# A change to a kernel

A Trainium2 kernel in raw Bass. Each change is traced through the code before it is run; then its result is given, and at the end why.

## The inputs

The reference program's inputs, by name, type and shape:

~~~text
dense_ctx: float32 [512, 16]
ids: int32 [512, 64]
tbl_0: float32 [1000, 16]
tbl_1: float32 [1250, 16]
tbl_2: float32 [125000, 16]
tbl_3: float32 [12500, 16]
tbl_4: float32 [1250, 16]
tbl_5: float32 [1250, 16]
tbl_6: float32 [1250, 16]
tbl_7: float32 [12500, 16]
tbl_8: float32 [125000, 16]
tbl_9: float32 [1000, 16]
tbl_10: float32 [12500, 16]
tbl_11: float32 [1250, 16]
tbl_12: float32 [12500, 16]
tbl_13: float32 [12500, 16]
tbl_14: float32 [125000, 16]
tbl_15: float32 [125000, 16]
tbl_16: float32 [12500, 16]
tbl_17: float32 [1250, 16]
tbl_18: float32 [125000, 16]
tbl_19: float32 [1250, 16]
tbl_20: float32 [1250, 16]
tbl_21: float32 [1000, 16]
tbl_22: float32 [12500, 16]
tbl_23: float32 [125000, 16]
tbl_24: float32 [1250, 16]
tbl_25: float32 [1000, 16]
tbl_26: float32 [12500, 16]
tbl_27: float32 [1000, 16]
tbl_28: float32 [12500, 16]
tbl_29: float32 [12500, 16]
tbl_30: float32 [125000, 16]
tbl_31: float32 [1000, 16]
tbl_32: float32 [12500, 16]
tbl_33: float32 [125000, 16]
tbl_34: float32 [12500, 16]
tbl_35: float32 [1250, 16]
tbl_36: float32 [125000, 16]
tbl_37: float32 [1250, 16]
tbl_38: float32 [12500, 16]
tbl_39: float32 [1000, 16]
tbl_40: float32 [12500, 16]
tbl_41: float32 [1250, 16]
tbl_42: float32 [1000, 16]
tbl_43: float32 [125000, 16]
tbl_44: float32 [125000, 16]
tbl_45: float32 [1000, 16]
tbl_46: float32 [125000, 16]
tbl_47: float32 [1250, 16]
tbl_48: float32 [1250, 16]
tbl_49: float32 [1000, 16]
tbl_50: float32 [1000, 16]
tbl_51: float32 [125000, 16]
tbl_52: float32 [1250, 16]
tbl_53: float32 [1000, 16]
tbl_54: float32 [1000, 16]
tbl_55: float32 [1250, 16]
tbl_56: float32 [125000, 16]
tbl_57: float32 [1000, 16]
tbl_58: float32 [1000, 16]
tbl_59: float32 [1000, 16]
tbl_60: float32 [1000, 16]
tbl_61: float32 [1000, 16]
tbl_62: float32 [1250, 16]
tbl_63: float32 [1250, 16]
W_top1: float32 [400, 512]
b_top1: float32 [512]
W_top2: float32 [512, 256]
b_top2: float32 [256]
W_top3: float32 [256, 1]
L0_rec_W0: float32 [4096, 128]
L0_rec_W1: float32 [8192, 128]
L0_rec_W2: float32 [8192, 128]
~~~

## The kernel

This version passes the check below. Parts that the changes do not touch are left out, as marked.

~~~python
from contextlib import ExitStack
import concourse.bass as bass
from concourse import mybir
F32 = mybir.dt.float32
F32R = mybir.dt.float32r
I32 = mybir.dt.int32
U32 = mybir.dt.uint32
ALU = mybir.AluOpType
ACT = mybir.ActivationFunctionType
AX_X = mybir.AxisListType.X
P = 128
FIELDS, DIM, BATCH = 64, 16, 512
NF = 128
CH = 512
SAMPLES = CH // DIM
CHUNKS = BATCH * DIM // CH
PER_BLOCK = P // SAMPLES
BLOCKS = CHUNKS // PER_BLOCK
XA, RB = 8, 16
N_X = FIELDS // XA
N_Y = FIELDS // RB
N_H = NF // RB
PAIR = 2
SUB = CH // P
SUB_B = P // DIM
HALF_B = SUB_B // 2
RING = 4
PROD = 4
HI = 3
RAW_AT = (3, 7)
LAG = 2
W2_I, W2_SLOTS = 4, 2
HIDDEN1, HIDDEN2, DENSE = 512, 256, 16
LAYER1_EARLY = 6
L1_A = [(1, c, a, c) for c in range(LAYER1_EARLY) for a in range(0, N_X, PAIR)]
L0 = [(0, c, a, c) for c in range(N_Y) for a in range(0, 2 * c + 2, PAIR)]
L0_MID = [(l, c, a, j + LAYER1_EARLY) for l, c, a, j in L0]
L1_B = [(1, c, a, c + N_Y) for c in range(LAYER1_EARLY, N_H) for a in range(0, N_X, PAIR)]
GROUPS = L1_A + L0_MID + L1_B
GROUPS_LAST = L1_A + [(1, c, a, c) for c in range(LAYER1_EARLY, N_H) for a in range(0, N_X, PAIR)]
N_G, N_R = len(GROUPS), N_Y + N_H
L0_END = len(L1_A) + len(L0)
W0_TILES = [(c, a) for c in range(N_Y) for a in range(2 * c + 2)]
KINDS = [("pool", "dve", "pool", "raw" if c in RAW_AT else "dve") for c in range(N_H)]
def kind_of(group):
    layer, c, a, _ = group
    return KINDS[c][a // PAIR] if layer else "raw"
def places(groups, *kinds):
    return [g for g, x in enumerate(groups) if kind_of(x) in kinds]
def split_places(groups):
    return places(groups, "pool", "dve")
N_SPLIT, N_POOL, N_DVE = (len(places(GROUPS, *k)) for k in (("pool", "dve"), ("pool",), ("dve",)))
W1_SPLIT = {(c, a + i): n for n, (c, a, i) in enumerate(
    (c, a, i) for c in range(N_H) for a in range(0, N_X, PAIR) if KINDS[c][a // PAIR] != "raw" for i in range(PAIR))}
W1_RAW = {(c, a + i): n for n, (c, a, i) in enumerate(
    (c, a, i) for c in range(N_H) for a in range(0, N_X, PAIR) if KINDS[c][a // PAIR] == "raw" for i in range(PAIR))}
XCOL_AT = 0
XT_AT = (1, 2, 3, 4)
H2T_AT = 6
G_AT = (9, 13)
F_LOADS = FIELDS // W2_I
F_AT = tuple(16 + 3 * k // 2 for k in range(F_LOADS))
X_LOADS_AT = 5
RHS_LEAD = 8
NEXT_H_AT = L0_END + 4
def first_of(groups, g):
    return g == 0 or groups[g - 1][3] != groups[g][3]
def first_place(groups, j):
    return next(g for g, x in enumerate(groups) if x[3] == j)
def groups_before(t, g):
    return t * N_G + (len(L0) + g)
def rhs_before(t, j):
    return t * N_R + (N_Y + j)
def prod_slot(q, g):
    return (len(L0) + N_G * (q + 1) + g) % PROD
assert PER_BLOCK * N_G % PROD == 0
def back(groups, start, g, depth, *kinds):
    here = places(groups, *kinds)
    ahead = L0 if start else GROUPS
    there = [x - len(ahead) for x in places(ahead, *kinds)]
    every = there + here
    at = every.index(g) - depth
    return every[at] if at >= 0 else None
def side_before(bt, q):
    if q < 0:
        return 4
    return bt * 21 + (5 + 4 * q + (4 if q > 2 else 0))
def build(nc, ins, out):
    with ExitStack() as ctx:
        def sb(name, shape, dt=F32):
            return ctx.enter_context(nc.sbuf_tensor(f"{name}_sb", shape, dt))
        def psum(name, shape):
            return ctx.enter_context(nc.psum_tensor(name, shape, F32))
        def sem(name):
            return ctx.enter_context(nc.semaphore(name))
        x_dram = nc.dram_tensor("x_scratch", [FIELDS, CHUNKS * CH], F32, kind="Internal").ap()
        h1_dram = nc.dram_tensor("h1_scratch", [NF, CHUNKS * CH], F32, kind="Internal").ap()
        ident = sb("ident", [P, P])
        mask = sb("mask", [P, HALF_B])
        w0 = sb("w0", [P, len(W0_TILES), NF])
        w1_raw = sb("w1_raw", [P, len(W1_RAW), NF])
        w1_hi = sb("w1_hi", [P, len(W1_SPLIT), NF], F32R)
        w1_lo = sb("w1_lo", [P, len(W1_SPLIT), NF], F32R)
        w2 = sb("w2", [P, W2_SLOTS, W2_I, NF])
        ids = sb("ids", [P, BLOCKS, FIELDS], I32)
        ids_now = sb("ids_now", [P, FIELDS], I32)
        rows = sb("rows", [P, FIELDS, DIM])
        xt = sb("xt", [FIELDS, P, DIM])
        x_tiles = sb("x_tiles", [P, 2, N_X, CH])
        rhs_ring = sb("rhs_ring", [P, RING, CH])
        hi = sb("hi", [P, HI, PAIR, CH], F32R)
# ... lines 112 to 122 left out
        w0_back = x_tiles[:, 1].rearrange("p a n -> p (a n)")[:, 0:len(W0_TILES) * NF]
        w1_whole = gsum[:].rearrange("p i b -> p (i b)")[:, 0:len(W1_SPLIT) * NF]
        w1_hi_flat = w1_hi[:].rearrange("p k n -> p (k n)")
        w1_lo_flat = w1_lo[:].rearrange("p k n -> p (k n)")
# ... lines 127 to 139 left out
        side = psum("side", [P, 2, CH])
        ids_loaded = sem("ids_loaded")
        consts_loaded = sem("consts_loaded")
        w0_loaded = sem("w0_loaded")
        w0_summed = sem("w0_summed")
        w1_loaded = sem("w1_loaded")
        w1_hi_ready = sem("w1_hi_ready")
        w1_lo_ready = sem("w1_lo_ready")
        w2_loaded = [sem(f"w2_loaded{k}") for k in range(W2_SLOTS)]
        w2_free = sem("w2_free")
        top_loaded = sem("top_loaded")
        ids_copied = sem("ids_copied")
        rows_gathered = sem("rows_gathered")
        x_stored = sem("x_stored")
        x_loaded = [sem(f"x_loaded{k}") for k in range(2)]
        rhs_loaded = [sem(f"rhs_loaded{k}") for k in range(RING)]
        rhs_ready = sem("rhs_ready")
        prod_ready = sem("prod_ready")
# ... lines 158 to 164 left out
        side_filled = sem("side_filled")
        side_copied = sem("side_copied")
# ... lines 167 to 171 left out
        pe_passed = sem("pe_passed")
        pool_passed = sem("pool_passed")
        block = ctx.enter_context(nc.Block())
        def each_chunk(eng, chunk):
            chunk(0, -1, 0)
            with eng.Fori(0, BLOCKS - 1) as bt:
                for q in range(PER_BLOCK):
                    chunk(bt, q, bt * PER_BLOCK + (q + 1))
            for q in range(PER_BLOCK - 1):
                chunk(BLOCKS - 1, q, (BLOCKS - 1) * PER_BLOCK + q + 1)
        def is_last(t):
            return isinstance(t, int) and t == CHUNKS - 1
        def groups_of(t):
            return GROUPS_LAST if is_last(t) else GROUPS
        def makes_xt(bt, q):
            return q == 2 and not (isinstance(bt, int) and bt == BLOCKS - 1)
        def wait_lo(eng, kind, t, index):
            if kind == "pool":
                eng.wait_ge(lo_pool_ready, t * N_POOL + (index + 1))
            else:
                eng.wait_ge(lo_dve_ready, t * N_DVE + (index + 1))
        @block.sync
        def _(sp):
            def load_x(t, par):
                cols = bass.ds(t * CH, CH)
                for a in range(N_X):
                    src = x_dram[a * XA:(a + 1) * XA, cols].unsqueeze(1).to_broadcast([XA, RB, CH])
                    sp.dma_start(x_tiles[:, par, a, :], src).then_inc(x_loaded[par], 16)
            def load_rhs(slot, src):
                rep = src.unsqueeze(0).to_broadcast([XA, RB, CH])
                sp.dma_start(rhs_ring[:, slot, :], rep).then_inc(rhs_loaded[slot], 16)
            sp.dma_start(ids[:], ins["ids"].rearrange("(t p) f -> p t f", p=P)).then_inc(ids_loaded, 16)
            sp.dma_start(ident[:], ins["identity"]).then_inc(consts_loaded, 16)
            sp.dma_start(mask[:], ins["sample_mask"]).then_inc(consts_loaded, 16)
            sp.dma_start(w0[:], ins["w0_tiles"][0]).then_inc(w0_loaded, 16)
            sp.dma_start(w0_back, ins["w0_tiles"][1].rearrange("p t n -> p (t n)")).then_inc(w0_loaded, 16)
            sp.dma_start(w1_whole, ins["w1_split"]).then_inc(w1_loaded, 16)
            sp.dma_start(w1_raw[:], ins["w1_raw"]).then_inc(w1_loaded, 16)
            sp.wait_ge(x_stored, 16)
            load_x(0, 0)
            for c in range(N_Y):
                load_rhs(c % RING, x_dram[c * RB:(c + 1) * RB, 0:CH])
            def w2_load(bt, k):
                sp.wait_ge(w2_free, bt * F_LOADS + (k + 1))
                sp.dma_start(w2[:, k % W2_SLOTS], ins["w2_rows"][:, k * W2_I:(k + 1) * W2_I, :]).then_inc(
                    w2_loaded[k % W2_SLOTS], 16)
            def load_place(q, t, j, last=False):
                if not (q < 0 and N_Y + j < RING):
                    sp.wait_ge(rhs_ready, rhs_before(t, j - (RING - 1)))
                layer, c = next((x[0], x[1]) for x in (GROUPS_LAST if last else GROUPS) if x[3] == j)
                source, cols = (h1_dram, bass.ds(t * CH, CH)) if layer else (x_dram, bass.ds(t * CH + CH, CH))
                load_rhs((N_Y + j) % RING, source[c * RB:(c + 1) * RB, cols])
            def first_places(t, q):
                sp.wait_ge(h1_stored, t * 16 + 16)
                for j in range(2):
                    load_place(q, t, j)
            first_places(0, -1)
            def chunk(bt, q, t):
                last = is_last(t)
                w2_done = 0
                for g in range(len(groups_of(t))):
                    if g == X_LOADS_AT:
                        sp.wait_ge(prod_ready, groups_before(t, 0))
                        if q < 0:
                            sp.wait_ge(w0_summed, 1)
                        if q == 2 and not last:
                            sp.wait_ge(x_stored, bt * 16 + 32)
                        if not last:
                            load_x(t + 1, q % 2)
                        else:
                            for dst, src in (
                                (wt1[:, 0:3, :], ins["W_top1"][0:3 * P, :].rearrange("(k p) n -> p k n", p=P)),
                                (wt1[0:DENSE, 3, :], ins["W_top1"][3 * P:3 * P + DENSE, :]),
                                (wt2, ins["W_top2"].rearrange("(k p) n -> p k n", p=P)),
                                (wt3, ins["w_top3_cols"]), (bt1, ins["b_top1_cols"]),
                                (bt2, ins["b_top2_cols"]), (dense, ins["dense_rows"]),
                            ):
                                sp.dma_start(dst, src).then_inc(top_loaded, 16)
                    for j in range(2, N_H if last else N_R):
                        if g == max(first_place(groups_of(t), j) - RHS_LEAD, 0):
                            load_place(q, t, j, last)
                    while q == 3 and w2_done < F_LOADS and F_AT[max(w2_done - W2_SLOTS, 0)] < g:
                        w2_load(bt, w2_done)
                        w2_done += 1
                    if g == NEXT_H_AT and not last:
                        first_places(t + 1, (q + 1) % PER_BLOCK)
                for k in range(w2_done, F_LOADS if q == 3 else 0):
                    w2_load(bt, k)
            each_chunk(sp, chunk)
            for k in range(F_LOADS):
                w2_load(BLOCKS - 1, k)
            sp.wait_ge(hid_copied, 7)
            sp.dma_start(out.rearrange("b o -> o b"), y).then_inc(y_stored, 16)
            sp.wait_ge(y_stored, 16)
        @block.gpsimd
        def _(pool):
            def gather(bt, part):
                if part == 0:
                    if not isinstance(bt, int) or bt > 0:
                        pool.wait_ge(rows_gathered, bt * (16 * FIELDS))
                    pool.tensor_copy(ids_now[:], ids[:, bass.ds(bt, 1), :].rearrange("p o f -> p (o f)")).then_inc(ids_copied, 1)
                    pool.wait_ge(ids_copied, bt + 1)
                    pool.sem_inc(pool_passed, 1)
                for f in range(part * FIELDS // 4, (part + 1) * FIELDS // 4):
                    pool.indirect_dma_start(
                        rows[:, f, :], None, ins[f"tbl_{f}"],
                        bass.IndirectOffsetOnAxis(ap=ids_now[:, f:f + 1].bitcast(U32), axis=0),
                    ).then_inc(rows_gathered, 16)
            def diagonal(bt, q, half):
                for s in range(2 * half, 2 * half + 2):
                    src = xcol[:, q % 2, s, :].unsqueeze(1).to_broadcast([P, HALF_B, FIELDS])
                    on = mask[:].unsqueeze(2).to_broadcast([P, HALF_B, FIELDS])
                    pool.tensor_tensor(xdiag[:, s % 2], src, on, ALU.mult).then_inc(xdiag_ready, 1)
            def chunk(bt, q, t, to_gather=None):
                groups = groups_of(t)
                before = side_before(bt, q)
                g_uses = before + (6 if makes_xt(bt, q) else 2)
                for g, x in enumerate(groups):
                    if g == 0 and q >= 0:
                        pool.wait_ge(side_copied, before)
                        diagonal(bt, q, 0)
                    if g == G_AT[0] + 1 and q >= 0:
                        pool.wait_ge(side_filled, g_uses + 1)
                        diagonal(bt, q, 1)
                    if g == len(L1_A) and to_gather:
                        if to_gather[1] == 0:
                            pool.wait_ge(side_copied, before + 5)
                        gather(*to_gather)
                    if kind_of(x) == "pool":
                        subtract(groups, q, t, g)
            def subtract(groups, q, t, g):
                e, slot = split_places(groups).index(g), prod_slot(q, g)
                pool.wait_ge(hi_ready, t * N_SPLIT + (e + 1))
                pool.tensor_tensor(lo[:, slot], prod[:, slot], hi[:, e % HI].bitcast(F32),
                                   ALU.subtract).then_inc(lo_pool_ready, 1)
            pool.wait_ge(ids_loaded, 16)
            for part in range(4):
                gather(0, part)
            pool.wait_ge(consts_loaded, 32)
            pool.wait_ge(side_copied, 4)
            gather(1, 0)
            chunk(0, -1, 0, (1, 1))
            chunk(0, 0, 1, (1, 2))
            chunk(0, 1, 2, (1, 3))
            with pool.Fori(0, BLOCKS - 2) as bt:
                for part in range(4):
                    here = (bt, part + 2) if part < 2 else (bt + 1, part - 2)
                    chunk(*here, bt * PER_BLOCK + (3 + part), (bt + 2, part))
            for t in range(PER_BLOCK * (BLOCKS - 2) + 3, CHUNKS):
                chunk((t - 1) // PER_BLOCK, (t - 1) % PER_BLOCK, t)
            pool.wait_ge(side_copied, side_before(BLOCKS - 1, 2) + 4)
            diagonal(BLOCKS - 1, 3, 0)
            pool.wait_ge(side_filled, side_before(BLOCKS - 1, 2) + 4 + 2)
            diagonal(BLOCKS - 1, 3, 1)
        @block.vector
        def _(dve):
            dve.wait_ge(w0_loaded, 32)
            w0_flat = w0[:].rearrange("p t n -> p (t n)")
            dve.tensor_tensor(w0_flat, w0_flat, w0_back, ALU.add).then_inc(w0_summed, 1)
            dve.wait_ge(w1_hi_ready, 1)
            dve.tensor_tensor(w1_lo_flat, w1_whole, w1_hi_flat.bitcast(F32), ALU.subtract).then_inc(w1_lo_ready, 1)
            def operands(par, a, bank):
                return x_tiles[:, par, a:a + PAIR, :], rhs[:, bank:bank + 1, :].to_broadcast([P, PAIR, CH])
            def sum_over_d(layer, src, t):
                dve.tensor_reduce(
                    z[:, layer, bass.ds(t * SAMPLES, SAMPLES)], src[:].rearrange("p (b d) -> p b d", d=DIM),
                    AX_X, ALU.add).then_inc(z_summed, 1)
            for g, (_, c, a, j) in enumerate(L0):
                if first_of(L0, g):
                    dve.wait_ge(rhs_ready, j + 1)
                if g == 0:
                    dve.wait_ge(x_loaded[0], 16 * N_X)
                if g >= PROD:
                    dve.wait_ge(prod_used, g - (PROD - 1))
                dve.tensor_tensor(prod[:, g % PROD], *operands(0, a, j % 2), ALU.mult).then_inc(prod_ready, 1)
            dve.wait_ge(h1_copied, 1)
            sum_over_d(0, h1, 0)
            def product(groups, bt, q, t, g):
                layer, c, a, j = groups[g]
                kind = kind_of(groups[g])
                if first_of(groups, g):
                    dve.wait_ge(rhs_ready, rhs_before(t, j) + 1)
                if layer == 0 and g == len(L1_A):
                    dve.wait_ge(x_loaded[q % 2], 16 * N_X if q < 0 else bt * (32 * N_X) + 16 * N_X * (2 + q // 2))
                par = (q + 1) % 2 if layer else q % 2
                if kind == "dve":
                    d = places(groups, "dve").index(g)
                    if q >= 0 or d > 0:
                        dve.wait_ge(lo_dve_ready, t * N_DVE + d)
                    dve.tensor_tensor(prod_ps[:], *operands(par, a, j % 2), ALU.mult).then_inc(prod_ready, 1)
                    return
                wait_slot(t, g)
# ... lines 364 to 366 left out
            def subtract(groups, q, t, g):
                e = split_places(groups).index(g)
                dve.wait_ge(hi_ready, t * N_SPLIT + (e + 1))
                wait_slot(t, g)
                dve.tensor_tensor(lo[:, prod_slot(q, g)], prod_ps[:], hi[:, e % HI].bitcast(F32),
                                  ALU.subtract).then_inc(lo_dve_ready, 1)
            def chunk(bt, q, t):
                last = is_last(t)
                groups = groups_of(t)
                for g in range(len(groups)):
                    if g == 8 and q >= 0:
                        dve.wait_ge(h2_copied, t)
                        sum_over_d(1, h2, t - 1)
                    if g == L0_END + 3 and not last:
                        dve.wait_ge(h1_copied, t + 2)
                        sum_over_d(0, h1, t + 1)
                    product(groups, bt, q, t, g)
                    if g > 0 and kind_of(groups[g - 1]) == "dve":
                        subtract(groups, q, t, g - 1)
# ... lines 386 to 389 left out
        def _(act):
            def copy_rhs(slot, bank, loads, free):
                act.wait_ge(rhs_loaded[slot], loads)
                if free is not None:
                    act.wait_ge(prod_ready, free)
                act.activation(rhs[:, bank, :], rhs_ring[:, slot, :], ACT.Copy).then_inc(rhs_ready, 1)
            def copy_xt(k, before):
                act.wait_ge(side_filled, before + 1)
                dst = xt[:, :, 4 * k:4 * k + 4].rearrange("f b d -> f d b")
                act.activation(dst, side[0:FIELDS, 0, :].rearrange("f (d b) -> f d b", d=4), ACT.Copy).then_inc(side_copied, 1)
            def store_xt(bt, before):
                act.wait_ge(side_copied, before)
                act.dma_start(x_dram[:, bass.ds(bt * (P * DIM), P * DIM)], xt[:].rearrange("f b d -> f (b d)")).then_inc(x_stored, 16)
            def copy_h1(t, bank):
                first = isinstance(t, int) and t == 0
                act.wait_ge(prod_used, len(L0) if first else groups_before(t, L0_END - N_G))
                if not first:
                    act.wait_ge(h1_stored, t * 16)
                    act.wait_ge(z_summed, 1 if isinstance(t, int) and t == 1 else t * 2 - 2)
                act.activation(h1[:], acc[:, bank, :], ACT.Copy).then_inc(h1_copied, 1)
                act.wait_ge(h1_copied, t + 1)
                act.dma_start(h1_dram[:, bass.ds(t * CH, CH)], h1[:]).then_inc(h1_stored, 16)
# ... lines 412 to 414 left out
            def copy_h2t(before):
                act.wait_ge(side_filled, before + 1)
                act.activation(h2t[:].rearrange("p s n -> p (s n)"), side[:, 0, :], ACT.Copy).then_inc(side_copied, 1)
# ... lines 418 to 429 left out
            def round_hi(groups, q, t, g):
# ... lines 431 to 437 left out
                else:
                    src = prod[:, prod_slot(q, g)]
                act.activation(hi[:, e % HI], src, ACT.Copy).then_inc(hi_ready, 1)
            act.wait_ge(w1_loaded, 32)
            act.activation(w1_hi_flat, w1_whole, ACT.Copy).then_inc(w1_hi_ready, 1)
            for k in range(4):
                copy_xt(k, k)
            store_xt(0, 4)
            for c in range(N_Y):
                copy_rhs(c % RING, c % 2, 16, None if c < 2 else sum(1 for x in L0 if x[3] <= c - 2))
            copy_h1(0, 0)
            def chunk(bt, q, t):
                last = is_last(t)
                groups = groups_of(t)
                before = side_before(bt, q)
                def copy(j):
                    if j < 2:
                        done = -(N_X // PAIR) if j == 0 else 0
                    else:
                        done = sum(1 for x in groups if x[3] <= j - 2)
                    slot = (N_Y + j) % RING
                    loads = t * (16 * N_R // RING) + 16 * ((N_Y + j) // RING + 1)
                    copy_rhs(slot, j % 2, loads, groups_before(t, done))
                def side_work(g, before):
                    if g == XCOL_AT:
                        if q >= 0:
                            copy_h2(t - 1, q % 2)
                        act.wait_ge(side_filled, before + 1)
                        act.activation(xcol[:, (q + 1) % 2], side[:, 0, 0:SUB * FIELDS].rearrange("p (s f) -> p s f", s=SUB),
                                       ACT.Copy).then_inc(side_copied, 1)
                        before = before + 1
                    if g in XT_AT and makes_xt(bt, q):
                        if g == XT_AT[0]:
                            act.wait_ge(x_stored, bt * 16 + 16)
                        copy_xt(XT_AT.index(g), before)
                        before = before + 1
                        if g == XT_AT[-1]:
                            store_xt(bt + 1, before)
                    if q >= 0 and g == H2T_AT:
                        copy_h2t(before)
                        before = before + 1
                    if q >= 0 and g in G_AT:
                        copy_g(q, G_AT.index(g), before)
                        before = before + 1
                    if g == L0_END and not last:
                        copy_h1(t + 1, q % 2)
                    return before
                for g in range(len(groups)):
                    j = groups[g][3]
                    if first_of(groups, g):
                        if j == 0:
                            copy(0)
                        if j + 1 <= groups[-1][3]:
                            copy(j + 1)
                    if kind_of(groups[g]) != "raw":
                        round_hi(groups, q, t, g)
                    if g >= LAG:
                        before = side_work(g - LAG, before)
                for g in range(len(groups) - LAG, len(groups)):
                    before = side_work(g, before)
                if q == 3:
                    copy_z3(bt, before)
# ... lines 500 to 513 left out
            act.wait_ge(hid_done, 7)
            act.activation(y, side[0:1, 0, :], ACT.Copy).then_inc(hid_copied, 1)
        @block.tensor
        def _(pe):
            def side_free(before):
                pe.wait_ge(side_copied, before)
                pe.sem_inc(pe_passed, 1)
            def turn_xt(k, bt, before):
                if k == 0:
                    pe.wait_ge(rows_gathered, bt * (16 * FIELDS) + 16 * FIELDS)
                    pe.sem_inc(pe_passed, 1)
                if not isinstance(before, int) or before > 0:
                    side_free(before)
                for d in range(4):
                    last = pe.transpose(side[0:FIELDS, 0, d * P:(d + 1) * P], rows[:, :, 4 * k + d], ident[:])
                last.then_inc(side_filled, 1)
            def layer0(g, n, slot, bank):
                _, c, a, _ = L0[g]
                pe.wait_ge(prod_ready, n + 1)
                for i in range(PAIR):
                    mm = pe.matmul(acc[:, bank, :], w0[:, W0_TILES.index((c, a + i)), :], prod[:, slot, i, :],
                                   start=g == 0 and i == 0, stop=g == len(L0) - 1 and i == PAIR - 1,
                                   skip_group_check=True)
                mm.then_inc(prod_used, 1)
# ... lines 538 to 578 left out
            def contract_w2(bt, k, before):
                if k == 0:
                    pe.wait_ge(side_copied, before)
                pe.wait_ge(w2_loaded[k % W2_SLOTS], bt * (16 * F_LOADS // W2_SLOTS) + 16 * (k // W2_SLOTS + 1))
                for i in range(W2_I):
                    mm = pe.matmul(side[:, 0, 0:P], w2[:, k % W2_SLOTS, i, :], gsum[:, k * W2_I + i, :],
                                   start=k == 0 and i == 0, stop=k == F_LOADS - 1 and i == W2_I - 1,
                                   skip_group_check=True)
                mm.then_inc(w2_free, 1)
                if k == F_LOADS - 1:
                    pe.drain().then_inc(side_filled, 1)
            pe.sem_inc(w2_free, W2_SLOTS)
            pe.wait_ge(consts_loaded, 32)
            for k in range(4):
                turn_xt(k, 0, k)
            pe.wait_ge(w0_summed, 1)
            for g in range(len(L0)):
                layer0(g, g, g % PROD, 0)
            pe.wait_ge(w1_lo_ready, 1)
            def chunk(bt, q, t):
                groups = groups_of(t)
                before = side_before(bt, q)
                loads = 0
                for g, (layer, c, a, j) in enumerate(groups):
                    if g == 0:
                        pe.wait_ge(h1_copied, t + 1)
                    if g == XCOL_AT:
                        side_free(before)
                        for s in range(SUB):
                            xs = xt[:, (q + 1) % 4 * SAMPLES + s * SUB_B:(q + 1) % 4 * SAMPLES + (s + 1) * SUB_B, :]
                            mm = pe.transpose(side[:, 0, s * FIELDS:(s + 1) * FIELDS], xs.rearrange("f b d -> f (b d)"),
                                              ident[0:FIELDS, 0:FIELDS])
                        mm.then_inc(side_filled, 1)
                        before = before + 1
                    if g in XT_AT and makes_xt(bt, q):
                        turn_xt(XT_AT.index(g), bt + 1, before)
                        before = before + 1
                    if q >= 0 and g == H2T_AT:
                        pe.wait_ge(h2_copied, t)
                        turn_h2(before)
                        before = before + 1
                    if q >= 0 and g in G_AT:
                        form_g(bt, q, G_AT.index(g), before)
                        before = before + 1
                    if q == 3 and g in F_AT:
                        contract_w2(bt, loads, before)
                        loads += 1
                    if layer == 0:
                        layer0(g - len(L1_A), groups_before(t, g), prod_slot(q, g), q % 2)
                    else:
                        layer1(groups, q, t, g)
            each_chunk(pe, chunk)
            pe.wait_ge(h2_copied, CHUNKS)
            tail = side_before(BLOCKS - 1, 2) + 4
            turn_h2(tail)
# ... lines 634 to 656 left out
def kernel(**inputs):
    import numpy as np
    import concourse.bacc as bacc
    from concourse.bass_utils import run_bass_kernel_spmd
    f = {k: np.ascontiguousarray(np.asarray(v)) for k, v in inputs.items()}
    arrays = {f"tbl_{i}": f[f"tbl_{i}"] for i in range(FIELDS)}
    arrays["ids"] = f["ids"]
    for name in ("W_top1", "W_top2"):
        arrays[name] = f[name]
    pairs0 = f["L0_rec_W0"].reshape(FIELDS, FIELDS, NF)
# ... lines 667 to 672 left out
    arrays["w0_tiles"] = np.ascontiguousarray(np.stack([np.stack(there, 1), np.stack(back, 1)]))
    pairs1 = f["L0_rec_W1"].reshape(N_X, XA, N_H, RB, NF)
    w1_tiles = pairs1.transpose(1, 3, 2, 0, 4).reshape(P, N_H, N_X, NF)
    arrays["w1_split"] = np.ascontiguousarray(np.concatenate([w1_tiles[:, c, a] for c, a in W1_SPLIT], 1))
    arrays["w1_raw"] = np.ascontiguousarray(np.stack([w1_tiles[:, c, a] for c, a in W1_RAW], 1))
# ... lines 678 to 683 left out
    arrays["sample_mask"] = np.ascontiguousarray(np.tile(np.kron(np.eye(HALF_B), np.ones((DIM, 1))), (2, 1)).astype(np.float32))
    nc = bacc.Bacc("TRN2", target_bir_lowering=False, num_devices=1)
    ins = {k: nc.dram_tensor(k, a.shape, mybir.dt.from_np(a.dtype), kind="ExternalInput").ap() for k, a in arrays.items()}
    out = nc.dram_tensor("out", (BATCH, 1), F32, kind="ExternalOutput").ap()
# ... lines 688 to 691 left out
~~~

## The check

Each version is built for the chip and then run in the instruction-level simulator with its race detector on. The run must end, and the outputs must be finite and agree with the reference within bounds. A version can fail by a data race, a semaphore race, a deadlock, NaN or inf, wrong values, a read of memory that it has not written, or a refusal by the build. The simulator fills memory that was never written with NaN and refuses most reads of bytes that still belong to an earlier tile. The race detector takes semaphore waits and drains, with what follows from them, as order. Queue order serves between TensorE's matmuls and transposes, except in the row-tile case below; on another engine it does not order a compute instruction's write after an earlier compute instruction's read, whatever the distance. It also counts as data races, when nothing orders them, two engines on one PSUM bank and 32-partition quadrant, reads included; two matmuls from different row tiles of one tiling mode into one bank and quadrant; and two Pool instructions in which different Q7 cores both read or both write the same 16 partitions, the cores being counted from each operand's start partition. A wait on an engine's compute instruction covers its earlier compute instructions. Most reads of SBUF or PSUM bytes last written under another tensor's name are refused, padding included.

## Change 1, to the kernel above

~~~diff
--- before.py
+++ after.py
@@ -25,22 +25,28 @@
 SUB_B = P // DIM
 HALF_B = SUB_B // 2
 RING = 4
-PROD = 4
+PROD = 6
 HI = 3
-RAW_AT = (3, 7)
+RAW_AT = range(8)
 LAG = 2
 W2_I, W2_SLOTS = 4, 2
+STEP_F = P // SAMPLES
+STEPS = FIELDS // STEP_F
+QUARTERS = N_Y
 HIDDEN1, HIDDEN2, DENSE = 512, 256, 16
-LAYER1_EARLY = 6
-L1_A = [(1, c, a, c) for c in range(LAYER1_EARLY) for a in range(0, N_X, PAIR)]
-L0 = [(0, c, a, c) for c in range(N_Y) for a in range(0, 2 * c + 2, PAIR)]
-L0_MID = [(l, c, a, j + LAYER1_EARLY) for l, c, a, j in L0]
-L1_B = [(1, c, a, c + N_Y) for c in range(LAYER1_EARLY, N_H) for a in range(0, N_X, PAIR)]
-GROUPS = L1_A + L0_MID + L1_B
-GROUPS_LAST = L1_A + [(1, c, a, c) for c in range(LAYER1_EARLY, N_H) for a in range(0, N_X, PAIR)]
+ORDER = [(1, 0), (1, 1), (1, 2), (1, 3), (1, 4), (1, 5), (0, 0), (0, 1), (0, 2), (0, 3), (1, 6), (1, 7)]
+def groups_for(order):
+    return [(layer, c, a, j) for j, (layer, c) in enumerate(order)
+            for a in range(0, N_X if layer else 2 * c + 2, PAIR)]
+L0 = groups_for([(0, c) for c in range(N_Y)])
+GROUPS = groups_for(ORDER)
+GROUPS_LAST = groups_for([x for x in ORDER if x[0]])
+L0_AT = [g for g, x in enumerate(GROUPS) if x[0] == 0]
+L0_END = L0_AT[-1] + 1
 N_G, N_R = len(GROUPS), N_Y + N_H
-L0_END = len(L1_A) + len(L0)
 W0_TILES = [(c, a) for c in range(N_Y) for a in range(2 * c + 2)]
+def quarter(k):
+    return slice(k * STEPS // QUARTERS, (k + 1) * STEPS // QUARTERS)
 KINDS = [("pool", "dve", "pool", "raw" if c in RAW_AT else "dve") for c in range(N_H)]
 def kind_of(group):
     layer, c, a, _ = group
@@ -55,12 +61,12 @@
 W1_RAW = {(c, a + i): n for n, (c, a, i) in enumerate(
     (c, a, i) for c in range(N_H) for a in range(0, N_X, PAIR) if KINDS[c][a // PAIR] == "raw" for i in range(PAIR))}
 XCOL_AT = 0
-XT_AT = (1, 2, 3, 4)
 H2T_AT = 6
 G_AT = (9, 13)
 F_LOADS = FIELDS // W2_I
 F_AT = tuple(16 + 3 * k // 2 for k in range(F_LOADS))
 X_LOADS_AT = 5
+X_STORE_AT = 38
 RHS_LEAD = 8
 NEXT_H_AT = L0_END + 4
 def first_of(groups, g):
@@ -73,7 +79,7 @@
     return t * N_R + (N_Y + j)
 def prod_slot(q, g):
     return (len(L0) + N_G * (q + 1) + g) % PROD
-assert PER_BLOCK * N_G % PROD == 0
+assert PER_BLOCK * N_G % PROD == 0 and N_SPLIT % HI == 0
 def back(groups, start, g, depth, *kinds):
     here = places(groups, *kinds)
     ahead = L0 if start else GROUPS
@@ -83,8 +89,8 @@
     return every[at] if at >= 0 else None
 def side_before(bt, q):
     if q < 0:
-        return 4
-    return bt * 21 + (5 + 4 * q + (4 if q > 2 else 0))
+        return 0
+    return bt * (4 * PER_BLOCK + 1) + (1 + 4 * q)
 def build(nc, ins, out):
     with ExitStack() as ctx:
         def sb(name, shape, dt=F32):
@@ -102,10 +108,11 @@
         w1_hi = sb("w1_hi", [P, len(W1_SPLIT), NF], F32R)
         w1_lo = sb("w1_lo", [P, len(W1_SPLIT), NF], F32R)
         w2 = sb("w2", [P, W2_SLOTS, W2_I, NF])
-        ids = sb("ids", [P, BLOCKS, FIELDS], I32)
-        ids_now = sb("ids_now", [P, FIELDS], I32)
-        rows = sb("rows", [P, FIELDS, DIM])
-        xt = sb("xt", [FIELDS, P, DIM])
+        ids = sb("ids", [P, CHUNKS, STEPS], I32)
+        table_rows = sb("table_rows", [P, STEPS], I32)
+        rows_now = sb("rows_now", [P, STEPS], I32)
+        rows = sb("rows", [P, 2, STEPS, DIM])
+        xt = sb("xt", [FIELDS, CH])
         x_tiles = sb("x_tiles", [P, 2, N_X, CH])
         rhs_ring = sb("rhs_ring", [P, RING, CH])
         hi = sb("hi", [P, HI, PAIR, CH], F32R)
@@ -148,9 +155,13 @@
         w2_loaded = [sem(f"w2_loaded{k}") for k in range(W2_SLOTS)]
         w2_free = sem("w2_free")
         top_loaded = sem("top_loaded")
-        ids_copied = sem("ids_copied")
+        rows_known = sem("rows_known")
+        first_gathered = [sem(f"first_gathered{k}") for k in range(QUARTERS)]
         rows_gathered = sem("rows_gathered")
+        first_stored = [sem(f"first_stored{k}") for k in range(QUARTERS)]
         x_stored = sem("x_stored")
+        x_first_loaded = [sem(f"x_first_loaded{k}") for k in range(QUARTERS)]
+        xt_loaded = sem("xt_loaded")
         x_loaded = [sem(f"x_loaded{k}") for k in range(2)]
         rhs_loaded = [sem(f"rhs_loaded{k}") for k in range(RING)]
         rhs_ready = sem("rhs_ready")
@@ -183,8 +194,8 @@
             return isinstance(t, int) and t == CHUNKS - 1
         def groups_of(t):
             return GROUPS_LAST if is_last(t) else GROUPS
-        def makes_xt(bt, q):
-            return q == 2 and not (isinstance(bt, int) and bt == BLOCKS - 1)
+        def gathers(t):
+            return not isinstance(t, int) or t + 2 < CHUNKS
         def wait_lo(eng, kind, t, index):
             if kind == "pool":
                 eng.wait_ge(lo_pool_ready, t * N_POOL + (index + 1))
@@ -192,25 +203,42 @@
                 eng.wait_ge(lo_dve_ready, t * N_DVE + (index + 1))
         @block.sync
         def _(sp):
+            def x_tile_rows(a, t):
+                src = x_dram[a * XA:(a + 1) * XA, bass.ds(t * CH, CH)]
+                return src.unsqueeze(1).to_broadcast([XA, RB, CH])
             def load_x(t, par):
-                cols = bass.ds(t * CH, CH)
                 for a in range(N_X):
-                    src = x_dram[a * XA:(a + 1) * XA, cols].unsqueeze(1).to_broadcast([XA, RB, CH])
-                    sp.dma_start(x_tiles[:, par, a, :], src).then_inc(x_loaded[par], 16)
+                    sp.dma_start(x_tiles[:, par, a, :], x_tile_rows(a, t)).then_inc(x_loaded[par], 16)
+            def load_xt(t):
+                sp.dma_start(xt[:], x_dram[:, bass.ds(t * CH, CH)]).then_inc(xt_loaded, 16)
+            def store_rows(t, slot, steps, stored):
+                for f in range(STEP_F):
+                    dst = x_dram[STEP_F * steps.start + f:STEP_F * steps.stop:STEP_F, bass.ds(t * CH, CH)]
+                    sp.dma_start(dst.rearrange("s (b d) -> b s d", d=DIM),
+                                 rows[f * SAMPLES:(f + 1) * SAMPLES, slot, steps, :]).then_inc(stored, 16)
             def load_rhs(slot, src):
                 rep = src.unsqueeze(0).to_broadcast([XA, RB, CH])
                 sp.dma_start(rhs_ring[:, slot, :], rep).then_inc(rhs_loaded[slot], 16)
-            sp.dma_start(ids[:], ins["ids"].rearrange("(t p) f -> p t f", p=P)).then_inc(ids_loaded, 16)
+            def first_x(k):
+                sp.wait_ge(first_stored[k], 16 * STEP_F)
+                for a in range(k * N_X // QUARTERS, (k + 1) * N_X // QUARTERS):
+                    sp.dma_start(x_tiles[:, 0, a, :], x_tile_rows(a, 0)).then_inc(x_first_loaded[k], 16)
+                load_rhs(k % RING, x_dram[k * RB:(k + 1) * RB, 0:CH])
+            sp.dma_start(ids[:], ins["ids_steps"]).then_inc(ids_loaded, 16)
+            sp.dma_start(table_rows[:], ins["table_rows"]).then_inc(ids_loaded, 16)
+            sp.dma_start(w0[:], ins["w0_tiles"][0]).then_inc(w0_loaded, 16)
+            sp.dma_start(w0_back, ins["w0_tiles"][1].rearrange("p t n -> p (t n)")).then_inc(w0_loaded, 16)
+            for k in range(QUARTERS):
+                sp.wait_ge(first_gathered[k], 16 * STEPS // QUARTERS)
+                store_rows(0, 0, quarter(k), first_stored[k])
+                if k:
+                    first_x(k - 1)
+            first_x(QUARTERS - 1)
+            load_xt(0)
             sp.dma_start(ident[:], ins["identity"]).then_inc(consts_loaded, 16)
             sp.dma_start(mask[:], ins["sample_mask"]).then_inc(consts_loaded, 16)
-            sp.dma_start(w0[:], ins["w0_tiles"][0]).then_inc(w0_loaded, 16)
-            sp.dma_start(w0_back, ins["w0_tiles"][1].rearrange("p t n -> p (t n)")).then_inc(w0_loaded, 16)
-            sp.dma_start(w1_whole, ins["w1_split"]).then_inc(w1_loaded, 16)
-            sp.dma_start(w1_raw[:], ins["w1_raw"]).then_inc(w1_loaded, 16)
-            sp.wait_ge(x_stored, 16)
-            load_x(0, 0)
-            for c in range(N_Y):
-                load_rhs(c % RING, x_dram[c * RB:(c + 1) * RB, 0:CH])
+            sp.wait_ge(rows_gathered, 16 * STEPS)
+            store_rows(1, 1, slice(0, STEPS), x_stored)
             def w2_load(bt, k):
                 sp.wait_ge(w2_free, bt * F_LOADS + (k + 1))
                 sp.dma_start(w2[:, k % W2_SLOTS], ins["w2_rows"][:, k * W2_I:(k + 1) * W2_I, :]).then_inc(
@@ -234,10 +262,12 @@
                         sp.wait_ge(prod_ready, groups_before(t, 0))
                         if q < 0:
                             sp.wait_ge(w0_summed, 1)
-                        if q == 2 and not last:
-                            sp.wait_ge(x_stored, bt * 16 + 32)
+                        if not last:
+                            sp.wait_ge(x_stored, t * (16 * STEP_F) + 16 * STEP_F)
                         if not last:
                             load_x(t + 1, q % 2)
+                            sp.wait_ge(side_copied, side_before(bt, q) + 1)
+                            load_xt(t + 1)
                         else:
                             for dst, src in (
                                 (wt1[:, 0:3, :], ins["W_top1"][0:3 * P, :].rearrange("(k p) n -> p k n", p=P)),
@@ -248,11 +278,16 @@
                             ):
                                 sp.dma_start(dst, src).then_inc(top_loaded, 16)
                     for j in range(2, N_H if last else N_R):
-                        if g == max(first_place(groups_of(t), j) - RHS_LEAD, 0):
+                        start = first_place(groups_of(t), j)
+                        earliest = 0 if groups_of(t)[start][0] else X_LOADS_AT
+                        if g == max(start - RHS_LEAD, earliest):
                             load_place(q, t, j, last)
                     while q == 3 and w2_done < F_LOADS and F_AT[max(w2_done - W2_SLOTS, 0)] < g:
                         w2_load(bt, w2_done)
                         w2_done += 1
+                    if g == X_STORE_AT and gathers(t):
+                        sp.wait_ge(rows_gathered, t * (16 * STEPS) + 16 * STEPS * 2)
+                        store_rows(t + 2, (q + 1) % 2, slice(0, STEPS), x_stored)
                     if g == NEXT_H_AT and not last:
                         first_places(t + 1, (q + 1) % PER_BLOCK)
                 for k in range(w2_done, F_LOADS if q == 3 else 0):
@@ -265,27 +300,26 @@
             sp.wait_ge(y_stored, 16)
         @block.gpsimd
         def _(pool):
-            def gather(bt, part):
-                if part == 0:
-                    if not isinstance(bt, int) or bt > 0:
-                        pool.wait_ge(rows_gathered, bt * (16 * FIELDS))
-                    pool.tensor_copy(ids_now[:], ids[:, bass.ds(bt, 1), :].rearrange("p o f -> p (o f)")).then_inc(ids_copied, 1)
-                    pool.wait_ge(ids_copied, bt + 1)
+            def gather(t, slot, k, gathered):
+                if k == 0:
+                    pool.tensor_tensor(rows_now[:], ids[:, bass.ds(t, 1), :].rearrange("p o s -> p (o s)"),
+                                       table_rows[:], ALU.add).then_inc(rows_known, 1)
+                    pool.wait_ge(rows_known, t + 1)
                     pool.sem_inc(pool_passed, 1)
-                for f in range(part * FIELDS // 4, (part + 1) * FIELDS // 4):
+                for s in range(STEPS)[quarter(k)]:
                     pool.indirect_dma_start(
-                        rows[:, f, :], None, ins[f"tbl_{f}"],
-                        bass.IndirectOffsetOnAxis(ap=ids_now[:, f:f + 1].bitcast(U32), axis=0),
-                    ).then_inc(rows_gathered, 16)
+                        rows[:, slot, s, :], None, ins["tables"],
+                        bass.IndirectOffsetOnAxis(ap=rows_now[:, s:s + 1].bitcast(U32), axis=0),
+                    ).then_inc(gathered, 16)
             def diagonal(bt, q, half):
                 for s in range(2 * half, 2 * half + 2):
                     src = xcol[:, q % 2, s, :].unsqueeze(1).to_broadcast([P, HALF_B, FIELDS])
                     on = mask[:].unsqueeze(2).to_broadcast([P, HALF_B, FIELDS])
                     pool.tensor_tensor(xdiag[:, s % 2], src, on, ALU.mult).then_inc(xdiag_ready, 1)
-            def chunk(bt, q, t, to_gather=None):
+            def chunk(bt, q, t):
                 groups = groups_of(t)
                 before = side_before(bt, q)
-                g_uses = before + (6 if makes_xt(bt, q) else 2)
+                g_uses = before + 2
                 for g, x in enumerate(groups):
                     if g == 0 and q >= 0:
                         pool.wait_ge(side_copied, before)
@@ -293,10 +327,15 @@
                     if g == G_AT[0] + 1 and q >= 0:
                         pool.wait_ge(side_filled, g_uses + 1)
                         diagonal(bt, q, 1)
-                    if g == len(L1_A) and to_gather:
-                        if to_gather[1] == 0:
-                            pool.wait_ge(side_copied, before + 5)
-                        gather(*to_gather)
+                    if x[0] == 0 and first_of(groups, g) and gathers(t):
+                        if x[1] == 0:
+                            pool.wait_ge(rows_gathered, t * (16 * STEPS) + 16 * STEPS)
+                            if q < 0:
+                                for k in range(QUARTERS):
+                                    pool.wait_ge(first_stored[k], 16 * STEP_F)
+                            else:
+                                pool.wait_ge(x_stored, t * (16 * STEP_F))
+                        gather(t + 2, (q + 1) % 2, x[1], rows_gathered)
                     if kind_of(x) == "pool":
                         subtract(groups, q, t, g)
             def subtract(groups, q, t, g):
@@ -304,21 +343,15 @@
                 pool.wait_ge(hi_ready, t * N_SPLIT + (e + 1))
                 pool.tensor_tensor(lo[:, slot], prod[:, slot], hi[:, e % HI].bitcast(F32),
                                    ALU.subtract).then_inc(lo_pool_ready, 1)
-            pool.wait_ge(ids_loaded, 16)
-            for part in range(4):
-                gather(0, part)
+            pool.wait_ge(ids_loaded, 32)
+            for k in range(QUARTERS):
+                gather(0, 0, k, first_gathered[k])
+            for k in range(QUARTERS):
+                pool.wait_ge(first_gathered[k], 16 * STEPS // QUARTERS)
+            for k in range(QUARTERS):
+                gather(1, 1, k, rows_gathered)
             pool.wait_ge(consts_loaded, 32)
-            pool.wait_ge(side_copied, 4)
-            gather(1, 0)
-            chunk(0, -1, 0, (1, 1))
-            chunk(0, 0, 1, (1, 2))
-            chunk(0, 1, 2, (1, 3))
-            with pool.Fori(0, BLOCKS - 2) as bt:
-                for part in range(4):
-                    here = (bt, part + 2) if part < 2 else (bt + 1, part - 2)
-                    chunk(*here, bt * PER_BLOCK + (3 + part), (bt + 2, part))
-            for t in range(PER_BLOCK * (BLOCKS - 2) + 3, CHUNKS):
-                chunk((t - 1) // PER_BLOCK, (t - 1) % PER_BLOCK, t)
+            each_chunk(pool, chunk)
             pool.wait_ge(side_copied, side_before(BLOCKS - 1, 2) + 4)
             diagonal(BLOCKS - 1, 3, 0)
             pool.wait_ge(side_filled, side_before(BLOCKS - 1, 2) + 4 + 2)
@@ -328,8 +361,6 @@
             dve.wait_ge(w0_loaded, 32)
             w0_flat = w0[:].rearrange("p t n -> p (t n)")
             dve.tensor_tensor(w0_flat, w0_flat, w0_back, ALU.add).then_inc(w0_summed, 1)
-            dve.wait_ge(w1_hi_ready, 1)
-            dve.tensor_tensor(w1_lo_flat, w1_whole, w1_hi_flat.bitcast(F32), ALU.subtract).then_inc(w1_lo_ready, 1)
             def operands(par, a, bank):
                 return x_tiles[:, par, a:a + PAIR, :], rhs[:, bank:bank + 1, :].to_broadcast([P, PAIR, CH])
             def sum_over_d(layer, src, t):
@@ -339,11 +370,12 @@
             for g, (_, c, a, j) in enumerate(L0):
                 if first_of(L0, g):
                     dve.wait_ge(rhs_ready, j + 1)
-                if g == 0:
-                    dve.wait_ge(x_loaded[0], 16 * N_X)
+                    dve.wait_ge(x_first_loaded[c], 16 * N_X // QUARTERS)
                 if g >= PROD:
                     dve.wait_ge(prod_used, g - (PROD - 1))
                 dve.tensor_tensor(prod[:, g % PROD], *operands(0, a, j % 2), ALU.mult).then_inc(prod_ready, 1)
+            dve.wait_ge(w1_hi_ready, 1)
+            dve.tensor_tensor(w1_lo_flat, w1_whole, w1_hi_flat.bitcast(F32), ALU.subtract).then_inc(w1_lo_ready, 1)
             dve.wait_ge(h1_copied, 1)
             sum_over_d(0, h1, 0)
             def product(groups, bt, q, t, g):
@@ -351,8 +383,8 @@
                 kind = kind_of(groups[g])
                 if first_of(groups, g):
                     dve.wait_ge(rhs_ready, rhs_before(t, j) + 1)
-                if layer == 0 and g == len(L1_A):
-                    dve.wait_ge(x_loaded[q % 2], 16 * N_X if q < 0 else bt * (32 * N_X) + 16 * N_X * (2 + q // 2))
+                if layer == 0 and g == L0_AT[0]:
+                    dve.wait_ge(x_loaded[q % 2], 16 * N_X if q < 0 else bt * (32 * N_X) + 16 * N_X * (1 + (q + 1) // 2))
                 par = (q + 1) % 2 if layer else q % 2
                 if kind == "dve":
                     d = places(groups, "dve").index(g)
@@ -393,13 +425,6 @@
                 if free is not None:
                     act.wait_ge(prod_ready, free)
                 act.activation(rhs[:, bank, :], rhs_ring[:, slot, :], ACT.Copy).then_inc(rhs_ready, 1)
-            def copy_xt(k, before):
-                act.wait_ge(side_filled, before + 1)
-                dst = xt[:, :, 4 * k:4 * k + 4].rearrange("f b d -> f d b")
-                act.activation(dst, side[0:FIELDS, 0, :].rearrange("f (d b) -> f d b", d=4), ACT.Copy).then_inc(side_copied, 1)
-            def store_xt(bt, before):
-                act.wait_ge(side_copied, before)
-                act.dma_start(x_dram[:, bass.ds(bt * (P * DIM), P * DIM)], xt[:].rearrange("f b d -> f (b d)")).then_inc(x_stored, 16)
             def copy_h1(t, bank):
                 first = isinstance(t, int) and t == 0
                 act.wait_ge(prod_used, len(L0) if first else groups_before(t, L0_END - N_G))
@@ -438,13 +463,12 @@
                 else:
                     src = prod[:, prod_slot(q, g)]
                 act.activation(hi[:, e % HI], src, ACT.Copy).then_inc(hi_ready, 1)
+            act.dma_start(w1_whole, ins["w1_split"]).then_inc(w1_loaded, 16)
+            act.dma_start(w1_raw[:], ins["w1_raw"]).then_inc(w1_loaded, 16)
+            for c in range(N_Y):
+                copy_rhs(c % RING, c % 2, 16, None if c < 2 else sum(1 for x in L0 if x[3] <= c - 2))
             act.wait_ge(w1_loaded, 32)
             act.activation(w1_hi_flat, w1_whole, ACT.Copy).then_inc(w1_hi_ready, 1)
-            for k in range(4):
-                copy_xt(k, k)
-            store_xt(0, 4)
-            for c in range(N_Y):
-                copy_rhs(c % RING, c % 2, 16, None if c < 2 else sum(1 for x in L0 if x[3] <= c - 2))
             copy_h1(0, 0)
             def chunk(bt, q, t):
                 last = is_last(t)
@@ -466,13 +490,6 @@
                         act.activation(xcol[:, (q + 1) % 2], side[:, 0, 0:SUB * FIELDS].rearrange("p (s f) -> p s f", s=SUB),
                                        ACT.Copy).then_inc(side_copied, 1)
                         before = before + 1
-                    if g in XT_AT and makes_xt(bt, q):
-                        if g == XT_AT[0]:
-                            act.wait_ge(x_stored, bt * 16 + 16)
-                        copy_xt(XT_AT.index(g), before)
-                        before = before + 1
-                        if g == XT_AT[-1]:
-                            store_xt(bt + 1, before)
                     if q >= 0 and g == H2T_AT:
                         copy_h2t(before)
                         before = before + 1
@@ -515,18 +532,6 @@
             act.activation(y, side[0:1, 0, :], ACT.Copy).then_inc(hid_copied, 1)
         @block.tensor
         def _(pe):
-            def side_free(before):
-                pe.wait_ge(side_copied, before)
-                pe.sem_inc(pe_passed, 1)
-            def turn_xt(k, bt, before):
-                if k == 0:
-                    pe.wait_ge(rows_gathered, bt * (16 * FIELDS) + 16 * FIELDS)
-                    pe.sem_inc(pe_passed, 1)
-                if not isinstance(before, int) or before > 0:
-                    side_free(before)
-                for d in range(4):
-                    last = pe.transpose(side[0:FIELDS, 0, d * P:(d + 1) * P], rows[:, :, 4 * k + d], ident[:])
-                last.then_inc(side_filled, 1)
             def layer0(g, n, slot, bank):
                 _, c, a, _ = L0[g]
                 pe.wait_ge(prod_ready, n + 1)
@@ -588,13 +593,11 @@
                 if k == F_LOADS - 1:
                     pe.drain().then_inc(side_filled, 1)
             pe.sem_inc(w2_free, W2_SLOTS)
-            pe.wait_ge(consts_loaded, 32)
-            for k in range(4):
-                turn_xt(k, 0, k)
             pe.wait_ge(w0_summed, 1)
             for g in range(len(L0)):
                 layer0(g, g, g % PROD, 0)
             pe.wait_ge(w1_lo_ready, 1)
+            pe.wait_ge(consts_loaded, 32)
             def chunk(bt, q, t):
                 groups = groups_of(t)
                 before = side_before(bt, q)
@@ -603,15 +606,14 @@
                     if g == 0:
                         pe.wait_ge(h1_copied, t + 1)
                     if g == XCOL_AT:
-                        side_free(before)
+                        if q >= 0:
+                            pe.wait_ge(side_copied, before)
+                        pe.wait_ge(xt_loaded, t * 16 + 16)
+                        pe.sem_inc(pe_passed, 1)
                         for s in range(SUB):
-                            xs = xt[:, (q + 1) % 4 * SAMPLES + s * SUB_B:(q + 1) % 4 * SAMPLES + (s + 1) * SUB_B, :]
-                            mm = pe.transpose(side[:, 0, s * FIELDS:(s + 1) * FIELDS], xs.rearrange("f b d -> f (b d)"),
+                            mm = pe.transpose(side[:, 0, s * FIELDS:(s + 1) * FIELDS], xt[:, s * P:(s + 1) * P],
                                               ident[0:FIELDS, 0:FIELDS])
                         mm.then_inc(side_filled, 1)
-                        before = before + 1
-                    if g in XT_AT and makes_xt(bt, q):
-                        turn_xt(XT_AT.index(g), bt + 1, before)
                         before = before + 1
                     if q >= 0 and g == H2T_AT:
                         pe.wait_ge(h2_copied, t)
@@ -624,7 +626,7 @@
                         contract_w2(bt, loads, before)
                         loads += 1
                     if layer == 0:
-                        layer0(g - len(L1_A), groups_before(t, g), prod_slot(q, g), q % 2)
+                        layer0(L0_AT.index(g), groups_before(t, g), prod_slot(q, g), q % 2)
                     else:
                         layer1(groups, q, t, g)
             each_chunk(pe, chunk)
@@ -659,8 +661,12 @@
     import concourse.bacc as bacc
     from concourse.bass_utils import run_bass_kernel_spmd
     f = {k: np.ascontiguousarray(np.asarray(v)) for k, v in inputs.items()}
-    arrays = {f"tbl_{i}": f[f"tbl_{i}"] for i in range(FIELDS)}
-    arrays["ids"] = f["ids"]
+    tables = [f[f"tbl_{i}"] for i in range(FIELDS)]
+    arrays = {"tables": np.concatenate(tables)}
+    first_row = np.cumsum([0] + [len(x) for x in tables[:-1]]).astype(np.int32).reshape(STEPS, STEP_F)
+    arrays["table_rows"] = np.ascontiguousarray(np.repeat(first_row.T, SAMPLES, axis=0))
+    by_step = f["ids"].reshape(CHUNKS, SAMPLES, STEPS, STEP_F).transpose(3, 1, 0, 2)
+    arrays["ids_steps"] = np.ascontiguousarray(by_step.reshape(P, CHUNKS, STEPS))
     for name in ("W_top1", "W_top2"):
         arrays[name] = f[name]
     pairs0 = f["L0_rec_W0"].reshape(FIELDS, FIELDS, NF)
~~~

### Trace

1. Hunks in order.
   - Constants: PROD 4 to 6, RAW_AT all eight c, STEP_F, STEPS, QUARTERS, ORDER, L0_AT, `quarter`, X_STORE_AT; XT_AT goes.
   - `side_before` recounted.
   - Buffers: ids, table_rows, rows_now, rows with two slots, xt `[64, 512]`.
   - Semaphores: rows_known, first_gathered, first_stored, x_first_loaded, xt_loaded.
   - SP: startup by quarters, `store_rows`, `load_xt`, new x_stored waits.
   - Pool: row numbers by an add, gathers per chunk, `each_chunk`.
   - DVE: w1_lo after the start products, a new x_loaded formula.
   - ACT: issues the w1 loads, loses `copy_xt` and `store_xt`.
   - PE: `side_free` and `turn_xt` go; transposes read xt directly.
   - Host: tables concatenated, ids and first rows reordered.

2. Numbers. SAMPLES=32, CHUNKS=16, PER_BLOCK=4, BLOCKS=4, STEP_F=4, STEPS=16. L0 has 1+2+3+4=10 groups, N_G=42, N_R=12, L0_AT=24..33, L0_END=34 as before. N_SPLIT=24, N_POOL=16, N_DVE=8. 168 % 6 = 0 and 24 % 3 = 0, so the assertion holds. `prod_slot(-1, 0)` is 10 % 6, following start slots 0..9 % 6.

3. Space. prod grows 8192 B; w1_hi and w1_lo shrink 6144 B each; w1_raw grows 6144 B; rows shrink 2048 B, xt 6144 B, index buffers 128 B. Net is -6272 B if lo is a view of prod, +1920 B if it is separate. Its declaration is left out. Printed tensors, with a separate lo and the obvious sizes for the hidden ones, would already have exceeded the 208 KiB usable in the passing version, so lo is very likely a view and the total shrinks.

4. Data mapping. Host ids become (f, b, chunk, step), so partition 32f+b, step s holds field 4s+f. `first_row.T` repeated 32 times has the same order. `store_rows` sends that partition to x_dram row 4s+f, column 32·16·t + 16b + d. For quarter k the slice is 16k+f to 16k+16 by 4: four rows, matching four steps, if a stepped slice is counted as Python counts it. The reading `xt[:, s * P:(s + 1) * P]` takes eight samples by 16, as the old view did. The Pool add has both inputs and output int32, which the Trainium skill's GPSIMD page calls exact.

5. Startup. Each quarter issues four gathers, 64 on first_gathered[k]; SP waits 64. Four stores give first_stored[k] 64, awaited in `first_x`. It loads tiles 2k and 2k+1, rows 16k..16k+15, exactly that quarter, and x_first_loaded[k] reaches 32. A start group of c reads tiles up to 2c+1, and DVE has by then waited quarters 0..c. `load_xt(0)` follows all four waits.

6. Could startup deadlock? ACT's copy_rhs for c=2 waits one product; DVE waits only w0 and x for it. PE layer0 needs w0_summed only. Then ACT does w1_hi, DVE w1_lo, ACT copy_h1 after ten prod_used, and DVE sums h1. PE then waits w1_lo_ready, which also covers w1_raw through w1_loaded 32. No cycle.

7. w0_back lies in x_tiles[:,1]. The first load into parity 1 waits `w0_summed`. w1_whole lies in gsum, 6144 of its elements, written by ACT's DMA under that name and awaited. Closed.

8. rows_now overwrite. Is a gather still reading it? `gather(1, 1, 0, ...)` follows waits for all first_gathered. In chunk t Pool waits rows_gathered t·256+256, the full total for chunks 1..t+1, before the add. rows_known is awaited at 1, 2, then t+3: one add each. The RAW from the Pool add to the gathers is covered by that wait.

9. rows slots. Chunk t gathers t+2 into slot t%2. Chunk 0 waits all first_stored; t=1 waits x_stored 64, chunk 1's four stores; t=13 waits 832, chunk 13's. Could chunk t+1's stores fill that count early? Those are issued at g=38 of chunk t-1, after SP's own wait for t·64 at g=5 there. That wait closes it.

10. Store and reload. At g=38 SP waits t·256+512: 512 for t=0, 3840 for t=13, which are all gathers so far. Next gathers cannot add earlier, since Pool waits the same total first. load_x(t+1) waits (t+1)·64: chunks 1..t+1 are stored. Layer-0 rhs loads start at g=16, after that wait. Chunks 14 and 15 gather nothing, and SP stores nothing there, by the same `gathers`.

11. xt. `load_xt(t + 1)` waits side_before+1, the ACT xcol copy, which waits PE's side_filled after the four transposes. PE waits xt_loaded 16t+16. So read and overwrite alternate.

12. side counts. Chunk -1 makes one use; later chunks make xcol, h2t and two g copies, plus z3 at q=3. Thus 1+4q and 17 per block. Pool's g_uses=before+2 matches. PE skips its first wait with nothing yet in side; the full columns 0..255 are written before the first copy.

13. Can the new SP wait at g=5 cycle? It needs PE at g=0 and ACT at g=2 of chunk t. Their rhs j=0,1 were requested in the previous chunk, j=2 at g=0, j=3 at g=4. Nothing there needs j=4. At g=38 SP needs Pool past g=30, which needs j≤6; j=10 and 11 were requested at 26 and 30. No cycle.

14. x_loaded. Parity 1: q=-1 gives 128, q=1 waits 256, q=3 waits 384. Parity 0: q=0 waits 128, q=2 waits 256. Each block adds 256, as issued. load_x overwrites only after prod_ready groups_before(t,0), when the last reader of that parity is done.

15. Splits. DVE's prod_ps product waits t·8+d on lo_dve_ready, so ACT's read and DVE's subtract are past. Each chunk ends on a raw group, so no subtract is dropped. wait_slot, layer1, round_hi, turn_h2 and form_g are left out or partly so; whether they name a removed helper is not judged.

16. Weighing. No printed line gives a fault. The riskiest new access is the gather of chunk t+2 into the slot whose store may still read; `pool.wait_ge(x_stored, t * (16 * STEP_F))` closes it, with SP's g=5 wait making the count exact. What remains is build treatment of the stepped DRAM slice and the hidden lines. A pass is forecast.

Verdict before the run: it passes the check (chance of passing: 79 in 100).

### Result

The version passed the check.

## Why change 1 passed

A near version failed with a semaphore race:

~~~text
SemaphoreRace: DVE (I-3200) waits for semaphore $128 x_loaded1 >= 256, which can be met by SP (I-361) (incremented it to 144), SP (I-366) (incremented it to 160), SP (I-371) (incremented it to 176), SP (I-376) (incremented it to 192), SP (I-381) (incremented it to 208), SP (I-386) (incremented it to 224), SP (I-391) (incremented it to 240), SP (I-396) (incremented it to 256) and also by SP (I-689) (incremented it to 272), SP (I-694) (incremented it to 288), SP (I-699) (incremented it to 304), SP (I-704) (incremented it to 320), SP (I-709) (incremented it to 336), SP (I-714) (incremented it to 352), SP (I-719) (incremented it to 368), SP (I-724) (incremented it to 384): on hardware the wait m [cut]
~~~

From that version to this one:

~~~diff
--- before.py
+++ after.py
@@ -385,6 +385,5 @@
                     dve.wait_ge(rhs_ready, rhs_before(t, j) + 1)
                 if layer == 0 and g == L0_AT[0]:
-                    loads = 1 if q < 0 else (q + 2) // 2
-                    dve.wait_ge(x_loaded[q % 2], 16 * N_X if q < 0 else bt * (32 * N_X) + 16 * N_X * loads)
+                    dve.wait_ge(x_loaded[q % 2], 16 * N_X if q < 0 else bt * (32 * N_X) + 16 * N_X * (1 + (q + 1) // 2))
                 par = (q + 1) % 2 if layer else q % 2
                 if kind == "dve":
~~~

The easiest break is the count for the x tiles. The change moves chunk 0's tiles from `x_loaded[0]` to `x_first_loaded`, so each parity's total must be recounted. `load_x(t + 1, q % 2)` adds 128. Parity 1 is loaded in chunks q = -1, 1, 3, giving 128, 256, 384; parity 0 in q = 0, 2, giving 128, 256. Each block adds 256 to both. `16 * N_X * (1 + (q + 1) // 2)` gives 128, 256, 256, 384 for q = 0 to 3: each wait asks for the full total of the load it needs.

The near version used `(q + 2) // 2`, that is 128, 128, 256, 256. Parity 0 was right. At q = 1 it asked for 128, already given by chunk q = -1; at q = 3 for 256, already given by q = 1. The message's wait for 256 is likely bt = 0, q = 3: the increments 144 to 256 are q = 1's load, and 272 to 384 are q = 3's, the one whose tiles are needed. DVE never waited for 256 before, so both loads could meet it. The rule behind the message is that an increment which a wait did not count must be ordered after that wait or after the increments that it counted. The Trainium skill's DMA page adds that only a DMA's full count shows that its data landed. In the earlier kernel `2 + q // 2` was right because the startup load also counted on parity 0.

On a chip. No chip run of this version is shown, and a pass in the simulator leaves that open.

The trace in hindsight. Step 14 decided it: it lists 128, 256 and 384 for parity 1, 128 and 256 for parity 0, and 256 per block, all of which recount.

Step 6 is false in "PE layer0 needs w0_summed only": `layer0` also waits `prod_ready` at n + 1. It is also false in "DVE waits only w0 and x for it": the first product waits `rhs_ready` 1 too. Neither makes a cycle.

Step 3 rested on a guess that lo is a view of prod, and step 15 left helpers unjudged. The result settles for this build that the memory fits, the stepped DRAM slice is accepted and the hidden helpers raise no failure.

To carry over. When a change moves a startup load to another semaphore, recount every later wait on the old one, for each parity, each loop position and the amount added per block. Compare each wait with the full total of the load whose data is read next.
